# A change to a kernel

A Trainium2 kernel in raw Bass. Each change is traced through the code before it is run; then its result is given, and at the end why.

## The inputs

From the reference program:

~~~python
kernel_name = 'mk_seq_preln_d1_jaxref_r4_785af5'
~~~

The reference program's inputs, by name, type and shape:

~~~text
L0_attn_x: float32 [32, 512, 256]
L0_attn_Wq: float32 [256, 256]
L0_attn_Wk: float32 [256, 256]
L0_attn_Wv: float32 [256, 256]
L0_attn_Wu: float32 [256, 256]
L0_attn_bu: float32 [256]
L0_ffn_W_r: float32 [256, 256]
L0_ffn_W_k: float32 [256, 256]
L0_ffn_W_v: float32 [256, 256]
L0_ffn_mu_r: float32 [256]
L0_ffn_mu_k: float32 [256]
~~~

## The kernel

This version passes the check below. Parts that the changes do not touch are left out, as marked.

~~~python
from contextlib import ExitStack
import concourse.bass as bass
from concourse import mybir
ALU = mybir.AluOpType
ACT = mybir.ActivationFunctionType
AX = mybir.AxisListType
F32 = mybir.dt.float32
F32R = mybir.dt.float32r
BF16 = mybir.dt.bfloat16
P = 128
B, T, C = 32, 512, 256
H, D = 16, 16
HALF = D // 2
CB = C // P
TC = T // P
GH = 4
NG = H // GH
UNITS = NG * TC
SCORES = UNITS * GH
LEAD = 7
COPIES = 3
SROWS = COPIES * D
MROWS = 2
PAIRS = H // 2
VW = D + 1
SLOTS = 2
EPS = 1e-5
FIRST, LAST = -3, B + 1
LOOP_FROM, LOOP_PAIRS = 2, 13
CONSTS = 7
LOOP_TO = LOOP_FROM + 2 * LOOP_PAIRS
class Seq:
    def __init__(self, add, i=None):
        self.add, self.i = add, i
    def plus(self, d):
        return Seq(self.add + d, self.i)
    def active(self):
        return self.i is not None or 0 <= self.add < B
    def index(self, eng):
        return self.add if self.i is None else eng.snap(self.i * 2 + self.add)
    def has(self, per, n):
        return self.i is not None or per * self.add + n > 0
    def count(self, per, n):
        if self.i is None:
            return min(max(per * self.add + n, 0), per * B)
        assert per * self.add + n > 0
        return self.i * (2 * per) + (per * self.add + n)
def layer_kernel(nc, x, wq, wk, wv, wu, bu, w_r, w_k, w_v, mu_r, mu_k, cos_t, sin_t, out):
    scratch = nc.dram_tensor("parts_scratch", [2, 2, 2 * D, H * T], F32)
    with ExitStack() as ctx:
        def sb(name, shape, dt=F32):
            return ctx.enter_context(nc.sbuf_tensor(name, shape, dt))
        def sem(name):
            return ctx.enter_context(nc.semaphore(name))
        ident = sb("ident", [P, P])
        WEIGHTS = ("q", "k", "v", "u", "r", "fk", "fv")
# ... lines 57 to 63 left out
        q_st = [sb(f"q_st{n}", [P, PAIRS, T], F32R) for n in range(2)]
        k_st = [sb(f"k_st{n}", [P, PAIRS, T], F32R) for n in range(2)]
        v_ext = [sb(f"v_ext{n}", [P, TC, H * VW + 32 - VW]) for n in range(2)]
        probs = sb("probs", [P, SLOTS, GH, T])
        xn = sb("xn", [P, TC, C])
        xnT_hi = sb("xnT_hi", [P, CB, T], F32R)
        xnT_lo = sb("xnT_lo", [P, CB, T], F32R)
# ... lines 71 to 101 left out
        st_ps = ctx.enter_context(nc.psum_tensor("st_ps", [P, 2, T], F32))
        s_ps = ctx.enter_context(nc.psum_tensor("s_ps", [P, 2, T], F32))
        pv_ps = ctx.enter_context(nc.psum_tensor("pv_ps", [P, 2, T], F32))
        d_ps = ctx.enter_context(nc.psum_tensor("d_ps", [P, 2, T], F32))
        w_qk_in, w_in, c_in, ident_ok, const_ok = sem("w_qk_in"), sem("w_in"), sem("c_in"), sem("ident_ok"), sem("const_ok")
        wT_ready, w_hi_done, wT_done = sem("wT_ready"), sem("w_hi_done"), sem("wT_done")
        x_in, xres_in, parts_out, stack_in = sem("x_in"), sem("xres_in"), sem("parts_out"), sem("stack_in")
        mrow_in, attn_in, out_stored = sem("mrow_in"), sem("attn_in"), sem("out_stored")
        st_ready, s_ready, pv_done = sem("st_ready"), sem("s_ready"), sem("pv_done")
        xT_ready, qk_ready, v_ready = sem("xT_ready"), sem("qk_ready"), sem("v_ready")
        mt_ready, wu_ready, yT_ready = sem("mt_ready"), sem("wu_ready"), sem("yT_ready")
        k_ready, r_ready, o_ready = sem("k_ready"), sem("r_ready"), sem("o_ready")
        exp_done, xn_done, xnT_done = sem("exp_done"), sem("xn_done"), sem("xnT_done")
        v_done, hi_done = sem("v_done"), sem("hi_done")
        yn_done, ynT_done = sem("yn_done"), sem("ynT_done")
        xnT_split = sem("xnT_split")
        r_hi_done, r_lo_done = sem("r_hi_done"), sem("r_lo_done")
        f_hi_done, f_lo_done = sem("f_hi_done"), sem("f_lo_done")
        a_hi_done, a_lo_done = sem("a_hi_done"), sem("a_lo_done")
        relu_done, tanh_done = sem("relu_done"), sem("tanh_done")
        max_done, msplit = sem("max_done"), sem("msplit")
        ln1_stat, ln2_stat = sem("ln1_stat"), sem("ln2_stat")
        ln1_scale, ln2_scale = sem("ln1_scale"), sem("ln2_scale")
        norm_step, attn_done = sem("norm_step"), sem("attn_done")
        res_done, gated = sem("res_done"), sem("gated")
        qk_done, rope_step = sem("qk_done"), sem("rope_step")
        sub2 = sem("sub2")
        bu_added, diff_done, shift_done = sem("bu_added"), sem("diff_done"), sem("shift_done")
        ksq_done, out_done = sem("ksq_done"), sem("out_done")
        dve_passed, sp_passed = sem("dve_passed"), sem("sp_passed")
        JOBS = [("O", -2, 1, gated, 2, 2), ("V", 1, 0, v_done, 2, 1), ("M", 0, 1, msplit, 8, 4),
                ("V", 1, 1, v_done, 2, 2), ("XT", 2, 0, xnT_split, 2, 1), ("XT", 2, 1, xnT_split, 2, 2),
                ("WU", -1, 0, res_done, 2, 1), ("WU", -1, 1, res_done, 2, 2), ("M", 0, 2, msplit, 8, 6),
                ("Q", 2, 0, qk_done, 4, 1), ("Q", 2, 1, qk_done, 4, 2),
                ("YT", -1, 0, ynT_done, 2, 1), ("YT", -1, 1, ynT_done, 2, 2),
                ("K", 2, 0, qk_done, 4, 3), ("M", 0, 3, msplit, 8, 8), ("K", 2, 1, qk_done, 4, 4),
                ("FK", -1, 0, relu_done, 2, 1), ("FK", -1, 1, relu_done, 2, 2),
                ("R", -1, 0, tanh_done, 2, 1), ("M", 1, 0, msplit, 8, 2), ("R", -1, 1, tanh_done, 2, 2),
                ("O", -1, 0, gated, 2, 1)]
        assert len(JOBS) % 2 == 0
        NUMBER = {(name, n): k for k, (name, _, n, *_) in enumerate(JOBS)}
        BANK = {job: k % 2 for job, k in NUMBER.items()}
        DENSE = ["O1", "V0", "V1", "XT", "WU0", "WU1", "Q0", "Q1", "YT", "K0", "K1", "FK0", "FK1", "R0", "R1", "O0"]
        MAX_T = {1: (0, 1), 5: (0, 2), 9: (0, 3), 13: (1, 0)}
        def bank_reader(b, n):
            while True:
                n -= 2
                if n < 0:
                    n += len(JOBS)
                    b = b.plus(-1)
                if b.i is None and b.add < FIRST:
                    return None
                _, d, _, done, per, k = JOBS[n]
                if b.plus(d).active():
                    return done, b.plus(d).count(per, k)
        def weight_bank(w):
            return (d_ps, st_ps, s_ps, pv_ps)[w // 2][:, w % 2, :]
        def steps(eng, body, first=FIRST):
            for b in range(first, LOOP_FROM):
                body(Seq(b), b % 2)
            with eng.Fori(0, LOOP_PAIRS) as i:
                for par in range(2):
                    body(Seq(LOOP_FROM + par, i), par)
            for b in range(LOOP_TO, LAST + 1):
                body(Seq(b), b % 2)
        def first(s):
            return s.i is None and s.add == 0
        def head_at(p):
            return PAIRS * (p % 2) + p // 2
        def row_max_at(b, u, j):
            n = GH * (u + LEAD) + j
            return (b, n) if n < SCORES else (b.plus(1), n - SCORES)
        def max_place(n):
            pair, half, qc = n // 8, 1 - n % 2, n % 8 // 2
            return half, pair, qc
        block = ctx.enter_context(nc.Block())
        @block.sync
        def _(sp):
            sp.dma_start(xn[:, :, :], x[0].rearrange("(c p) d -> p c d", p=P)).then_inc(x_in, 16)
            for w, src in enumerate((wq, wk, wv, wu, w_r, w_k, w_v)):
                dst, src = probs[:, w // GH, w % GH, :], src.rearrange("(o p) c -> p o c", p=P)
                if WEIGHTS[w] != "u":
                    sp.dma_start(dst.rearrange("p (o c) -> p o c", o=CB), src).then_inc(w_qk_in if w < 2 else w_in, 16)
                    continue
                for e in range(2):
                    for o in range(CB):
                        sp.dma_start(dst.rearrange("p (o i e c) -> p o i e c", o=CB, i=CB, e=2)[:, :, o, e, :],
                                     src.rearrange("p o (e i c) -> p o e i c", e=2, i=CB)[:, :, e, o, :]).then_inc(w_in, 16)
            sp.dma_start(cos_sb[:, :], cos_t).then_inc(c_in, 16)
            sp.dma_start(sin_sb[:, :], sin_t).then_inc(c_in, 16)
            sp.dma_start(bu_sb[:, :], bu.rearrange("(a c) -> a c", a=1).to_broadcast([P, C])).then_inc(c_in, 16)
            for n, mu in enumerate((mu_r, mu_k)):
                for o in range(CB):
                    sp.dma_start(mu_sb[:, n, o:o + 1],
                                 mu[o * P:(o + 1) * P].rearrange("(p a) -> p a", a=1)).then_inc(c_in, 16)
            def carry_wait(b):
                if b.i is not None:
                    sp.sem_inc(sp_passed, 1)
            def step(b, par):
                def store_out():
                    s = b.plus(-2)
                    if s.active():
                        n = s.index(sp)
                        sp.wait_ge(out_done, s.count(2, 2))
                        carry_wait(b)
                        sp.dma_start(out[n].rearrange("(c p) d -> p c d", p=P),
                                     gate[:, :, :]).then_inc(out_stored, 16)
                def load_stacks(go):
                    s = b.plus(1)
                    if not s.active():
                        return
                    if go == 0:
                        sp.wait_ge(parts_out, s.count(32, 32))
                        carry_wait(b)
                        if b.plus(-1).has(SCORES, SCORES):
                            sp.wait_ge(st_ready, b.plus(-1).count(SCORES, SCORES))
                    n = 1 - par
                    for half in range(2):
                        row, cols = 64 * half, slice(half * PAIRS * T, (half + 1) * PAIRS * T)
                        src_q, src_k = scratch[n, 0][:, cols], scratch[n, 1][:, cols]
                        twice = bass.AP(src_q.tensor, src_q.offset, [[H * T, D], [0, 2], [1, PAIRS * T]])
                        both = bass.AP(src_k.tensor, src_k.offset, [[H * T, D], [D * H * T, 2], [1, PAIRS * T]])
                        if go == 0:
                            pieces = ((q_st[n], row, 2 * D, twice), (k_st[n], row, 2 * D, both))
                        else:
                            pieces = ((q_st[n], row + 2 * D, D, src_q[D:2 * D]), (k_st[n], row + 2 * D, D, src_k[0:D]))
                        for dst, at, count, src in pieces:
                            sp.dma_start(dst[at:at + count, :, :].bitcast(F32).rearrange("p h t -> p (h t)"),
                                         src).then_inc(stack_in, 16)
                def move_attn(s, g):
                    if not s.active():
                        return
                    sp.wait_ge(attn_done, s.count(4, g + 1))
                    carry_wait(b)
                    if g == 0:
                        if s.plus(-1).has(2, 2):
                            sp.wait_ge(wu_ready, s.plus(-1).count(2, 2))
                    for j in range(GH):
                        row = P * (g // 2) + 64 * (j % 2) + D * (2 * (g % 2) + j // 2)
                        sp.dma_start(attnT[row % P:row % P + D, row // P, :],
                                     attn[32 * j:32 * j + D, :]).then_inc(attn_in, 16)
                def move_max(s, g):
                    if not s.active():
                        return
                    sp.wait_ge(msplit, s.count(8, 2 * g + 2))
                    dst = q_st[(s.add) % 2]
                    for half in range(2):
                        for m in range(MROWS):
                            row = 64 * half + SROWS + m
                            sp.dma_start(dst[row:row + 1, 2 * g:2 * g + 2, :].bitcast(F32)
                                         .rearrange("p h (c t) -> p (h c) t", c=TC),
                                         mparts[half * 2 * TC:(half + 1) * 2 * TC, m, :].bitcast(F32)).then_inc(mrow_in, 16)
                def load_residual():
                    if b.active():
                        n = b.index(sp)
                        if b.plus(-2).has(2, 2):
                            sp.wait_ge(out_done, b.plus(-2).count(2, 2))
                        carry_wait(b)
                        sp.dma_start(y[par][:, :, :], x[n].rearrange("(c p) d -> p c d", p=P)).then_inc(xres_in, 16)
                def load_x():
                    s = b.plus(3)
                    if s.active():
                        n = s.index(sp)
                        sp.wait_ge(xT_ready, b.plus(2).count(2, 2))
                        carry_wait(b)
                        sp.dma_start(xn[:, :, :], x[n].rearrange("(c p) d -> p c d", p=P)).then_inc(x_in, 16)
                def store_parts(s, half, t):
                    if s.active():
                        sp.wait_ge(sub2, s.count(2, t + 1))
                        carry_wait(b)
                        if s.plus(-2).has(128, 128):
                            sp.wait_ge(stack_in, s.plus(-2).count(128, 128))
                        sp.dma_start(scratch[half, t].rearrange("(k r i) (h c) -> (i h) (k r) c", k=2, r=2, h=H),
                                     parts[:, t, :, :, :].bitcast(F32).rearrange("p k r c -> p (k r) c")).then_inc(parts_out, 16)
                move_attn(b.plus(-1), 3)
                move_max(b, 1)
                store_out()
                store_parts(b.plus(1), 1 - par, 1)
                load_stacks(0)
                load_x()
                load_residual()
                move_max(b, 2)
                load_stacks(1)
                move_attn(b, 0)
                move_max(b, 3)
                move_attn(b, 1)
                move_max(b.plus(1), 0)
                move_attn(b, 2)
                store_parts(b.plus(2), par, 0)
            steps(sp, step, FIRST + 1)
            sp.wait_ge(out_stored, 16 * B)
        @block.gpsimd
        def _(pool):
            nc.gpsimd.memset(ident[:, :], 0.0).then_inc(ident_ok, 1)
            pool.wait_ge(ident_ok, 1)
            nc.gpsimd.affine_select(out=ident[:, :], in_=ident[:, :], compare_op=ALU.not_equal, fill=1.0, base=0,
                                    pattern=[[-1, P]], channel_multiplier=1).then_inc(ident_ok, 1)
            pool.wait_ge(ident_ok, 2)
            nc.gpsimd.memset(mhalf[:, :], -0.5).then_inc(const_ok, 1)
            pool.wait_ge(const_ok, 1)
            def step(b, par):
                def finish():
                    s = b.plus(-2)
                    if s.active():
                        for n in range(2):
                            pool.wait_ge(gated, s.count(2, n + 1))
                            t = gate[:, 2 * n:2 * n + 2, :]
                            nc.gpsimd.tensor_tensor(t, t, y[par][:, 2 * n:2 * n + 2, :], ALU.add).then_inc(out_done, 1)
                def add_bu():
                    s = b.plus(-1)
                    if s.active():
                        pool.wait_ge(xres_in, s.count(16, 16))
                        nc.gpsimd.tensor_tensor(y[1 - par][:, :, :], y[1 - par][:, :, :],
                                                bu_sb[:, :].rearrange("p (a c) -> p a c", a=1)
                                                .to_broadcast([P, TC, C]), ALU.add).then_inc(bu_added, 1)
                def rope_mults(t, r):
                    s = b.plus(2)
                    if s.active() and not first(s):
                        k = 6 * t + 2 * r
                        pool.wait_ge(qk_done, s.count(4, 2 * t + r + 1))
                        if r == 0:
                            if s.plus(-1).has(32, 32):
                                pool.wait_ge(parts_out, s.plus(-1).count(32, 32))
                            nc.gpsimd.tensor_tensor(rot[:, t, 1, :], rope_t[:, 0, :], sin_sb[:, :],
                                                    ALU.mult).then_inc(rope_step, 1)
                            nc.gpsimd.tensor_tensor(rot[:, t, 0, :], rope_t[:, 0, :], cos_sb[:, :],
                                                    ALU.mult).then_inc(rope_step, 1)
                        else:
                            pool.wait_ge(rope_step, s.count(12, k))
                            nc.gpsimd.tensor_tensor(rope_t[:, 0, :], rope_t[:, 1, :], cos_sb[:, :],
# ... lines 332 to 335 left out
                def rope_sums(t):
                    s = b.plus(2)
                    if s.active() and not first(s):
                        pool.wait_ge(rope_step, s.count(12, 6 * t + 3))
                        nc.gpsimd.tensor_tensor(rot[:, t, 1, :], rot[:, t, 1, :], rope_t[:, 0, :],
                                                ALU.add).then_inc(rope_step, 1)
                        pool.wait_ge(rope_step, s.count(12, 6 * t + 4))
                        nc.gpsimd.tensor_tensor(rot[:, t, 0, :], rot[:, t, 0, :], rope_t[:, 1, :],
                                                ALU.subtract).then_inc(rope_step, 1)
                def low_parts(t):
                    s = b.plus(2)
                    if s.active() and not first(s):
                        pool.wait_ge(hi_done, s.count(2, t + 1))
                        nc.gpsimd.tensor_tensor(parts[:, t, 1, :, :], rot[:, t, :, :], parts[:, t, 0, :, :],
                                                ALU.subtract).then_inc(sub2, 1)
                def difference(o):
                    s = b.plus(-1)
                    if s.active():
                        pool.wait_ge(ynT_done, s.count(2, o + 1))
                        if s.plus(-1).has(2, o + 1):
                            pool.wait_ge(r_lo_done, s.plus(-1).count(2, o + 1))
                        nc.gpsimd.tensor_tensor(xrT[:, o, :], ynT[:, o, 1:T + 1], ynT[:, o, 0:T],
                                                ALU.subtract).then_inc(diff_done, 1)
                def low_r(o):
                    s = b.plus(-1)
                    if s.active():
                        pool.wait_ge(r_hi_done, s.count(2, o + 1))
                        nc.gpsimd.tensor_tensor(r_lo[:, o, :], xrT[:, o, :], r_hi[:, o, :],
                                                ALU.subtract).then_inc(r_lo_done, 1)
                def low_a(o):
                    s = b.plus(-1)
                    if s.active():
                        pool.wait_ge(a_hi_done, s.count(2, o + 1))
                        nc.gpsimd.tensor_tensor(f_lo[:, o, :], attnT[:, o, :], f_hi[:, o, :],
                                                ALU.subtract).then_inc(a_lo_done, 1)
                def low_f(k, o):
                    s = b.plus(-1)
                    if s.active():
                        pool.wait_ge(f_hi_done, s.count(4, 2 * k + o + 1))
                        nc.gpsimd.tensor_tensor(f_lo[:, o, :], mixT[:, o, :], f_hi[:, o, :],
                                                ALU.subtract).then_inc(f_lo_done, 1)
                def scales(s, n, stat, scale, ve, mean, rs, nm):
                    if s.active():
                        a, z = 2 * n, 2 * n + 2
                        pool.wait_ge(stat, s.count(6, 3 * n + 3))
                        nc.gpsimd.tensor_tensor(rs[:, a:z], ve[:, a:z], mhalf[:, :], ALU.pow).then_inc(scale, 1)
                        pool.wait_ge(scale, s.count(4, 2 * n + 1))
                        nc.gpsimd.tensor_tensor(nm[:, a:z], mean[:, a:z], rs[:, a:z], ALU.mult).then_inc(scale, 1)
                def square(o):
                    s = b.plus(-1)
                    if s.active():
                        pool.wait_ge(relu_done, s.count(2, o + 1))
                        nc.gpsimd.tensor_tensor(mixT[:, o, :], mixT[:, o, :], mixT[:, o, :], ALU.mult).then_inc(ksq_done, 1)
# ... lines 389 to 405 left out
                low_r(1)
                scales(b.plus(3), 0, ln1_stat, ln1_scale, ve1, mean1, rs1, nm1)
                low_parts(0)
                square(1)
                low_f(1, 0)
                low_f(1, 1)
                scales(b.plus(3), 1, ln1_stat, ln1_scale, ve1, mean1, rs1, nm1)
                rope_sums(1)
                low_parts(1)
            step(Seq(FIRST), FIRST % 2)
            for n in range(2):
                pool.wait_ge(const_ok, 3 * n + 1)
                nc.gpsimd.memset(v_ext[n][:, :, :], 1.0).then_inc(const_ok, 1)
                for half in range(2):
                    pool.wait_ge(const_ok, 3 * n + 2 + half)
                    nc.gpsimd.memset(k_st[n][64 * half + 32:64 * half + 64, :, :].bitcast(F32), 1.0).then_inc(const_ok, 1)
            pool.wait_ge(const_ok, 7)
            nc.gpsimd.memset(ynT[:, :, 0:1], 0.0).then_inc(const_ok, 1)
            pool.wait_ge(const_ok, 8)
            pool.wait_ge(c_in, 16 * CONSTS)
            steps(pool, step, FIRST + 1)
        @block.scalar
        def _(act):
            def step(b, par):
                def v_evac(n):
                    s = b.plus(1)
                    if s.active():
                        act.wait_ge(v_ready, s.count(2, n + 1))
                        if b.plus(-1).has(UNITS, UNITS):
                            act.wait_ge(pv_done, b.plus(-1).count(UNITS, UNITS))
                        nc.scalar.activation(
                            v_ext[1 - par][:, 2 * n:2 * n + 2, 0:H * VW].rearrange("p c (h d) -> p c h d", h=H)[:, :, :, 0:D],
                            d_ps[:, BANK["V", n], :].rearrange("p (c h d) -> p c h d", c=2, h=H), ACT.Copy).then_inc(v_done, 1)
                def xT_evac(n):
                    s = b.plus(2)
                    if s.active():
                        act.wait_ge(xT_ready, s.count(2, n + 1))
                        if s.plus(-1).has(2, 2):
                            act.wait_ge(v_ready, s.plus(-1).count(2, 2))
                        nc.scalar.activation(xnT_hi[:, n, :], d_ps[:, BANK["XT", n], :], ACT.Copy).then_inc(xnT_done, 1)
                def yT_evac(n):
                    s = b.plus(-1)
                    if s.active():
                        act.wait_ge(yT_ready, s.count(2, n + 1))
                        if s.plus(-1).has(4, 4):
                            act.wait_ge(shift_done, s.plus(-1).count(4, 4))
                        if b.has(NG, 1):
                            act.wait_ge(attn_done, b.count(NG, 1))
                        nc.scalar.activation(ynT[:, n, 1:T + 1], d_ps[:, BANK["YT", n], :], ACT.Copy).then_inc(ynT_done, 1)
                def norm1(c):
                    s = b.plus(2)
                    if s.active():
                        act.wait_ge(ln1_scale, s.count(4, 2 * (c // 2) + 2))
                        nc.scalar.activation(xn[:, c, :], xn[:, c, :], ACT.Identity, scale=rs1[:, c:c + 1],
                                             bias=nm1[:, c:c + 1]).then_inc(xn_done, 1)
                def norm2(n):
                    s = b.plus(-1)
                    if s.active():
                        act.wait_ge(ln2_scale, s.count(4, 2 * n + 2))
                        if s.plus(-1).has(4, 4):
                            act.wait_ge(f_lo_done, s.plus(-1).count(4, 4))
                        for c in (2 * n, 2 * n + 1):
                            nc.scalar.activation(yn[:, c, :], y[1 - par][:, c, :], ACT.Identity, scale=rs2[:, c:c + 1],
                                                 bias=nm2[:, c:c + 1]).then_inc(yn_done, 1)
                def qk_evac(t, r):
                    s = b.plus(2)
                    if s.active():
                        act.wait_ge(qk_ready, s.count(4, 2 * t + r + 1))
                        if s.has(12, 6 * t):
                            act.wait_ge(rope_step, s.count(12, 6 * t))
                        nc.scalar.activation(rope_t[:, r, :], d_ps[:, BANK["QK"[t], r], :],
                                             ACT.Copy).then_inc(qk_done, 1)
                def high(t):
                    s = b.plus(2)
                    if s.active():
                        act.wait_ge(rope_step, s.count(12, 6 * t + 6))
                        nc.scalar.activation(parts[:, t, 0, :, :], rot[:, t, :, :], ACT.Copy).then_inc(hi_done, 1)
                def relu(n):
                    s = b.plus(-1)
                    if s.active():
                        act.wait_ge(k_ready, s.count(2, n + 1))
                        act.wait_ge(f_lo_done, s.count(4, n + 1))
                        nc.scalar.activation(mixT[:, n, :], d_ps[:, BANK["FK", n], :], ACT.Relu).then_inc(relu_done, 1)
                def high_r(o):
                    s = b.plus(-1)
                    if s.active():
                        act.wait_ge(shift_done, s.count(4, 3 + o))
                        if s.plus(-1).has(2, 2):
                            act.wait_ge(r_ready, s.plus(-1).count(2, 2))
                        nc.scalar.activation(r_hi[:, o, :], xrT[:, o, :], ACT.Copy).then_inc(r_hi_done, 1)
                def high_a(o):
                    s = b.plus(-1)
                    if s.active():
                        act.wait_ge(attn_in, s.count(64 * NG, 64 * 2 * (o + 1)))
                        if s.plus(-1).has(2, 2):
                            act.wait_ge(o_ready, s.plus(-1).count(2, 2))
                        nc.scalar.activation(f_hi[:, o, :], attnT[:, o, :], ACT.Copy).then_inc(a_hi_done, 1)
                def high_f(k, o):
                    s = b.plus(-1)
                    if not s.active():
                        return
                    if k == 0:
                        act.wait_ge(shift_done, s.count(4, 1 + o))
                        act.wait_ge(wu_ready, s.count(2, 2))
                    else:
                        act.wait_ge(ksq_done, s.count(2, o + 1))
                        act.wait_ge(k_ready, s.count(2, 2))
                    nc.scalar.activation(f_hi[:, o, :], mixT[:, o, :], ACT.Copy).then_inc(f_hi_done, 1)
                def tanh(n):
                    s = b.plus(-1)
                    if s.active():
                        act.wait_ge(r_ready, s.count(2, n + 1))
                        if s.has(16, 0):
                            act.wait_ge(out_stored, s.count(16, 0))
                        nc.scalar.activation(gate[:, 2 * n:2 * n + 2, :].rearrange("p c d -> p (c d)"),
                                             d_ps[:, BANK["R", n], :], ACT.Tanh, scale=0.5).then_inc(tanh_done, 1)
                extras = {(0, 0): [(norm1, 0)], (0, 2): [(norm1, 1)],
                          (1, 2): [(high_a, 0)], (1, 3): [(v_evac, 0)],
                          (2, 0): [(norm1, 2)], (2, 1): [(norm1, 3)], (2, 3): [(v_evac, 1)],
                          (3, 1): [(high_a, 1)], (3, 2): [(xT_evac, 0)], (3, 3): [(xT_evac, 1)],
                          (6, 0): [(norm2, 0)], (6, 3): [(qk_evac, 0, 0)],
                          (7, 2): [(norm2, 1)], (7, 3): [(qk_evac, 0, 1)], (8, 2): [(yT_evac, 0)],
                          (8, 3): [(yT_evac, 1)], (9, 3): [(qk_evac, 1, 0)], (10, 0): [(high_f, 0, 0)],
                          (10, 1): [(high_f, 0, 1)], (11, 1): [(high, 0)], (10, 3): [(qk_evac, 1, 1)],
                          (11, 0): [(high_r, 0)], (11, 3): [(relu, 0)], (12, 0): [(high_r, 1)],
                          (12, 3): [(relu, 1)], (13, 1): [(high_f, 1, 0)], (13, 3): [(tanh, 0)],
                          (14, 0): [(high_f, 1, 1)], (14, 3): [(tanh, 1)],
                          (15, 2): [(high, 1)]}
                for u in range(UNITS):
                    for j in range(GH):
                        if b.active():
                            n = GH * u + j
                            act.wait_ge(st_ready, b.count(SCORES, n + 1))
                            if j == 0:
                                if b.has(UNITS, u - SLOTS + 1):
                                    act.wait_ge(pv_done, b.count(UNITS, u - SLOTS + 1))
                            nc.scalar.activation(probs[:, u % SLOTS, j, :], st_ps[:, n % 2, :], ACT.Exp,
                                                 scale=float(D) ** -0.5).then_inc(exp_done, 1)
                        for f, *args in extras.get((u, j), []):
                            f(*args)
            steps(act, step)
        @block.vector
        def _(dve):
            def turned_weight(w, name):
                dve.wait_ge(wT_ready, w + 1)
                src = weight_bank(w).rearrange("p (o i c) -> p o i c", o=CB, i=CB)
                scale = 0.5 if name == "fv" else 1.0
                def places(tile):
                    for o in range(CB):
                        for i in range(CB):
                            if name in ("q", "k"):
                                yield (src[:, o, i, :].rearrange("p (h i r) -> p r i h", i=HALF, r=2),
                                       tile[:, i, :].rearrange("p (r i h) -> p r i h", r=2, h=H)[:, :, :, o * 8:o * 8 + 8])
                            else:
                                yield src[:, o, i, :], tile[:, i, o * P:(o + 1) * P]
                for block, dst in places(w_hi[name]):
                    nc.vector.tensor_scalar(dst, block, scale, None, ALU.mult).then_inc(w_hi_done, 1)
                dve.wait_ge(w_hi_done, 4 * w + 4)
                for (block, dst), (_, high) in zip(places(w_lo[name]), places(w_hi[name])):
                    for r in range(2) if name in ("q", "k") else (slice(None),):
                        ins = nc.vector.scalar_tensor_tensor(out=dst[:, r], in0=block[:, r], scalar=scale,
                                                             in1=high[:, r], op0=ALU.mult, op1=ALU.subtract)
                ins.then_inc(wT_done, 1)
            def step(b, par):
                def row_max(u, qc):
                    s, n = row_max_at(b, u, qc)
                    if s.active():
                        half, pair, chunk = max_place(n)
                        col = GH * TC * (pair // 2) + 2 * TC * half + TC * (pair % 2) + chunk
                        dve.wait_ge(s_ready, s.count(SCORES, n + 1))
                        nc.vector.tensor_reduce(mx[:, col:col + 1], s_ps[:, n % 2, :], AX.X, ALU.max).then_inc(max_done, 1)
                def split_max(s, g, half):
                    if not s.active():
                        return
                    m = d_ps[0:GH * TC, BANK["M", g], 0:P]
                    if half == 0:
                        dve.wait_ge(mt_ready, s.count(4, g + 1))
                        if s.has(64 * NG, 64 * g):
                            dve.wait_ge(mrow_in, s.count(64 * NG, 64 * g))
                        nc.vector.tensor_scalar(mparts[:, 0, :], m, -1.0, None, ALU.mult).then_inc(msplit, 1)
                    else:
                        dve.wait_ge(msplit, s.count(8, 2 * g + 1))
                        nc.vector.scalar_tensor_tensor(out=mparts[:, 1, :], in0=m, scalar=-1.0, in1=mparts[:, 0, :],
                                                       op0=ALU.mult, op1=ALU.subtract).then_inc(msplit, 1)
                def normalise(s, g, stage):
                    if not s.active():
                        return
                    blocks = sums.rearrange("p (k r) -> p k r", r=32)
                    if stage == 0:
                        dve.wait_ge(pv_done, s.count(UNITS, TC * (g + 1)))
                        if s.has(NG, g):
                            dve.wait_ge(attn_done, s.count(NG, g))
                        if g == 1 and s.plus(-1).has(4, 4):
                            dve.wait_ge(shift_done, s.plus(-1).count(4, 4))
                        nc.vector.transpose(sums, pv_ps[:, g % 2, :]).then_inc(norm_step, 1)
# ... lines 601 to 612 left out
                def residual(n):
                    s = b.plus(-1)
                    if not s.active():
                        return
                    if n == 0:
                        dve.wait_ge(bu_added, s.count(1, 1))
                    dve.wait_ge(wu_ready, s.count(2, n + 1))
                    t = y[1 - par][:, 2 * n:2 * n + 2, :].rearrange("p c d -> p (c d)")
                    nc.vector.tensor_tensor(t, d_ps[:, BANK["WU", n], :], t, ALU.add).then_inc(res_done, 1)
                def layer_stats(s, n, stage, done, src, stats, mv, ve, nm, used):
                    a, z = 2 * n, 2 * n + 2
                    chunks, per, k = range(a, z), 6, 3 * n
# ... lines 625 to 637 left out
                    nc.vector.tensor_scalar(ve[:, a:z], mv[:, a:z, 1], EPS, None, ALU.add)
                    nc.vector.tensor_scalar(nm[:, a:z], mv[:, a:z, 0], -1.0, None, ALU.mult).then_inc(done, 1)
                def stats1_of(n, stage):
                    s = b.plus(3)
                    if s.active():
                        if stage == 0:
                            dve.wait_ge(x_in, s.count(16, 16))
                        layer_stats(s, n, stage, ln1_stat, xn, stats1, mv1, ve1, mean1, xn_done)
                def stats2_of(n, stage):
                    s = b.plus(-1)
                    if s.active():
                        if stage == 0:
                            dve.wait_ge(res_done, s.count(2, n + 1))
                        layer_stats(s, n, stage, ln2_stat, y[1 - par], stats2, mv2, ve2, mean2, yn_done)
                def split_xnT(n):
                    s = b.plus(2)
                    if s.active():
                        dve.wait_ge(xnT_done, s.count(2, n + 1))
                        nc.vector.tensor_tensor(xnT_lo[:, n, :], d_ps[:, BANK["XT", n], :], xnT_hi[:, n, :],
                                                ALU.subtract).then_inc(xnT_split, 1)
                def shift(n, o):
                    s = b.plus(-1)
                    if not s.active():
                        return
                    if n == 1:
                        dve.wait_ge(diff_done, s.count(2, o + 1))
                        dve.wait_ge(yT_ready, s.count(2, 2))
                    dst = (xrT, mixT)[n]
                    nc.vector.scalar_tensor_tensor(out=dst[:, o, :], in0=xrT[:, o, :], in1=ynT[:, o, 0:T],
                                                   scalar=mu_sb[:, n, o:o + 1], op0=ALU.mult,
                                                   op1=ALU.add).then_inc(shift_done, 1)
                def gate_v(s, n):
                    if s.active():
                        dve.wait_ge(o_ready, s.count(2, n + 1))
                        dve.wait_ge(tanh_done, s.count(2, n + 1))
                        t = gate[:, 2 * n:2 * n + 2, :].rearrange("p c d -> p (c d)")
                        nc.vector.scalar_tensor_tensor(out=t, in0=t, scalar=1.0, in1=d_ps[:, BANK["O", n], :],
                                                       op0=ALU.add, op1=ALU.mult).then_inc(gated, 1)
                def first_rope(t):
                    if not first(b.plus(2)):
# ... lines 678 to 686 left out
                    nc.vector.tensor_tensor(rope_t[:, 1, :], rope_t[:, 1, :], sin_sb[:, :], ALU.mult).then_inc(rope_step, 1)
                    nc.vector.tensor_tensor(rot[:, t, 1, :], rot[:, t, 1, :], rope_t[:, 0, :], ALU.add).then_inc(rope_step, 1)
                    dve.wait_ge(rope_step, k + 4)
                    nc.vector.tensor_tensor(rot[:, t, 0, :], rot[:, t, 0, :], rope_t[:, 1, :],
                                            ALU.subtract).then_inc(rope_step, 1)
                def first_low(t):
                    if not first(b.plus(2)):
                        return
                    dve.wait_ge(hi_done, t + 1)
                    nc.vector.tensor_tensor(parts[:, t, 1, :, :], rot[:, t, :, :], parts[:, t, 0, :, :],
                                            ALU.subtract).then_inc(sub2, 1)
# ... lines 698 to 736 left out
        def _(pe):
# ... lines 738 to 748 left out
            pe.wait_ge(wT_done, 2)
            def step(b, par):
                def score_T(u, j):
                    if not b.active():
# ... lines 753 to 758 left out
                    if b.has(SCORES, n - 1):
                        pe.wait_ge(exp_done, b.count(SCORES, n - 1))
                    nc.tensor.matmul(st_ps[:, n % 2, :],
                                     k_st[par][row:row + SROWS + MROWS, slot, c * P:(c + 1) * P],
                                     q_st[par][row:row + SROWS + MROWS, slot, :], start=True, stop=True).then_inc(st_ready, 1)
                def score(u, j):
                    s, n = row_max_at(b, u, j)
# ... lines 766 to 769 left out
                    if n == 0:
                        pe.wait_ge(stack_in, s.count(128, 128))
                        if first(s):
                            pe.wait_ge(wT_done, 7)
                    if s.has(SCORES, n - 1):
                        pe.wait_ge(max_done, s.count(SCORES, n - 1))
                    nc.tensor.matmul(s_ps[:, n % 2, :], q_st[at][row:row + SROWS, slot, qc * P:(qc + 1) * P],
                                     k_st[at][row:row + SROWS, slot, :], start=True, stop=True).then_inc(s_ready, 1)
                def values(s, half, u):
                    if not s.active():
                        return
                    g, c = divmod(u, TC)
                    pe.wait_ge(exp_done, s.count(SCORES, GH * (u + 1)))
                    if u == 0:
                        pe.wait_ge(v_done, s.count(2, 2))
# ... lines 785 to 791 left out
                def open_bank(name, n):
                    free = bank_reader(b, NUMBER[name, n])
                    if free is not None:
                        pe.wait_ge(free[0], free[1])
                    return d_ps[:, BANK[name, n], :]
                def row_max_T(s, g):
                    if not s.active():
                        return
                    pe.wait_ge(max_done, s.count(SCORES, GH * TC * (g + 1)))
                    w = GH * TC
                    bank = open_bank("M", g)
                    nc.tensor.transpose(bank[0:w, 0:P], mx[:, g * w:(g + 1) * w], ident[:, :]).then_inc(mt_ready, 1)
                def turn(s, name, n, src, src_done, done):
                    if not s.active():
                        return
                    bank = open_bank(name, n)
                    pe.wait_ge(src_done, s.count(4, 4))
                    for c in range(TC):
                        ins = nc.tensor.transpose(bank[:, c * P:(c + 1) * P], src[:, c, n * P:(n + 1) * P], ident[:, :])
                    ins.then_inc(done, 1)
                def products(bank, w, x, first, last):
                    for k, (a, z) in enumerate(((0, 0), (0, 1), (1, 0))):
                        ins = nc.tensor.matmul(bank, w[a], x[z], start=first and k == 0, stop=last and k == 2)
                    return ins
                def channel_rows(s, name, n, i, w, src, src_done, per, k, done):
                    if not s.active():
                        return
                    bank = open_bank(name, n) if i == 0 else d_ps[:, BANK[name, n], :]
                    if i == 0:
                        pe.wait_ge(src_done, s.count(per, k))
                    ins = products(bank, [t[:, i, n * P:(n + 1) * P] for t in w], [t[:, i, :] for t in src],
                                   i == 0, i == CB - 1)
                    if i == CB - 1:
                        ins.then_inc(done, 1)
                def token_rows(s, name, n, m, w, src, src_done, per, k, done):
                    if not s.active():
                        return
# ... lines 829 to 838 left out
                def weight(name):
                    return w_hi[name], w_lo[name]
# ... lines 841 to 879 left out
_INS = ["L0_attn_x", "L0_attn_Wq", "L0_attn_Wk", "L0_attn_Wv", "L0_attn_Wu", "L0_attn_bu",
        "L0_ffn_W_r", "L0_ffn_W_k", "L0_ffn_W_v", "L0_ffn_mu_r", "L0_ffn_mu_k"]
def kernel(**inputs):
# ... lines 883 to 885 left out
    half = C // 2
    theta = (np.float32(1.0) / np.float32(10000.0) ** (np.arange(half, dtype=np.float32) / np.float32(half))).astype(np.float32)
    angle = np.arange(T, dtype=np.float32)[None, :] * theta[:, None]
    order = np.arange(half).reshape(H, HALF).T.reshape(-1)
# ... lines 890 to 892 left out
    for name, a in [(n, inputs[n]) for n in _INS] + list(tables.items()):
        a = np.ascontiguousarray(a)
        arrays[f"in_{name}_dram"] = a
        args.append(nc.dram_tensor(f"in_{name}_dram", a.shape, mybir.dt.from_np(a.dtype), kind="ExternalInput").ap())
    args.append(nc.dram_tensor("out_0_dram", (B, T, C), F32, kind="ExternalOutput").ap())
# ... lines 898 to 901 left out
~~~

## The check

Each version is built for the chip and then run in the instruction-level simulator with its race detector on. The run must end, and the outputs must be finite and agree with the reference within bounds. A version can fail by a data race, a semaphore race, a deadlock, NaN or inf, wrong values, a read of memory that it has not written, or a refusal by the build. The simulator fills memory that was never written with NaN and refuses most reads of bytes that still belong to an earlier tile. The race detector takes semaphore waits and drains, with what follows from them, as order. Queue order serves between TensorE's matmuls and transposes, except in the row-tile case below; on another engine it does not order a compute instruction's write after an earlier compute instruction's read, whatever the distance. It also counts as data races, when nothing orders them, two engines on one PSUM bank and 32-partition quadrant, reads included; two matmuls from different row tiles of one tiling mode into one bank and quadrant; and two Pool instructions in which different Q7 cores both read or both write the same 16 partitions, the cores being counted from each operand's start partition. A wait on an engine's compute instruction covers its earlier compute instructions. Most reads of SBUF or PSUM bytes last written under another tensor's name are refused, padding included.

## Change 1, to the kernel above

~~~diff
--- before.py
+++ after.py
@@ -128,7 +128,7 @@
         sub2 = sem("sub2")
         bu_added, diff_done, shift_done = sem("bu_added"), sem("diff_done"), sem("shift_done")
         ksq_done, out_done = sem("ksq_done"), sem("out_done")
-        dve_passed, sp_passed = sem("dve_passed"), sem("sp_passed")
+        dve_passed, sp_passed, act_passed = sem("dve_passed"), sem("sp_passed"), sem("act_passed")
         JOBS = [("O", -2, 1, gated, 2, 2), ("V", 1, 0, v_done, 2, 1), ("M", 0, 1, msplit, 8, 4),
                 ("V", 1, 1, v_done, 2, 2), ("XT", 2, 0, xnT_split, 2, 1), ("XT", 2, 1, xnT_split, 2, 2),
                 ("WU", -1, 0, res_done, 2, 1), ("WU", -1, 1, res_done, 2, 2), ("M", 0, 2, msplit, 8, 6),
@@ -206,28 +206,6 @@
                         carry_wait(b)
                         sp.dma_start(out[n].rearrange("(c p) d -> p c d", p=P),
                                      gate[:, :, :]).then_inc(out_stored, 16)
-                def load_stacks(go):
-                    s = b.plus(1)
-                    if not s.active():
-                        return
-                    if go == 0:
-                        sp.wait_ge(parts_out, s.count(32, 32))
-                        carry_wait(b)
-                        if b.plus(-1).has(SCORES, SCORES):
-                            sp.wait_ge(st_ready, b.plus(-1).count(SCORES, SCORES))
-                    n = 1 - par
-                    for half in range(2):
-                        row, cols = 64 * half, slice(half * PAIRS * T, (half + 1) * PAIRS * T)
-                        src_q, src_k = scratch[n, 0][:, cols], scratch[n, 1][:, cols]
-                        twice = bass.AP(src_q.tensor, src_q.offset, [[H * T, D], [0, 2], [1, PAIRS * T]])
-                        both = bass.AP(src_k.tensor, src_k.offset, [[H * T, D], [D * H * T, 2], [1, PAIRS * T]])
-                        if go == 0:
-                            pieces = ((q_st[n], row, 2 * D, twice), (k_st[n], row, 2 * D, both))
-                        else:
-                            pieces = ((q_st[n], row + 2 * D, D, src_q[D:2 * D]), (k_st[n], row + 2 * D, D, src_k[0:D]))
-                        for dst, at, count, src in pieces:
-                            sp.dma_start(dst[at:at + count, :, :].bitcast(F32).rearrange("p h t -> p (h t)"),
-                                         src).then_inc(stack_in, 16)
                 def move_attn(s, g):
                     if not s.active():
                         return
@@ -251,20 +229,6 @@
                             sp.dma_start(dst[row:row + 1, 2 * g:2 * g + 2, :].bitcast(F32)
                                          .rearrange("p h (c t) -> p (h c) t", c=TC),
                                          mparts[half * 2 * TC:(half + 1) * 2 * TC, m, :].bitcast(F32)).then_inc(mrow_in, 16)
-                def load_residual():
-                    if b.active():
-                        n = b.index(sp)
-                        if b.plus(-2).has(2, 2):
-                            sp.wait_ge(out_done, b.plus(-2).count(2, 2))
-                        carry_wait(b)
-                        sp.dma_start(y[par][:, :, :], x[n].rearrange("(c p) d -> p c d", p=P)).then_inc(xres_in, 16)
-                def load_x():
-                    s = b.plus(3)
-                    if s.active():
-                        n = s.index(sp)
-                        sp.wait_ge(xT_ready, b.plus(2).count(2, 2))
-                        carry_wait(b)
-                        sp.dma_start(xn[:, :, :], x[n].rearrange("(c p) d -> p c d", p=P)).then_inc(x_in, 16)
                 def store_parts(s, half, t):
                     if s.active():
                         sp.wait_ge(sub2, s.count(2, t + 1))
@@ -277,11 +241,7 @@
                 move_max(b, 1)
                 store_out()
                 store_parts(b.plus(1), 1 - par, 1)
-                load_stacks(0)
-                load_x()
-                load_residual()
                 move_max(b, 2)
-                load_stacks(1)
                 move_attn(b, 0)
                 move_max(b, 3)
                 move_attn(b, 1)
@@ -427,6 +387,45 @@
         @block.scalar
         def _(act):
             def step(b, par):
+                def carry_wait():
+                    if b.i is not None:
+                        act.sem_inc(act_passed, 1)
+                def load_stacks(go):
+                    s = b.plus(1)
+                    if not s.active():
+                        return
+                    if go == 0:
+                        act.wait_ge(parts_out, s.count(32, 32))
+                        carry_wait()
+                        if b.plus(-1).has(SCORES, SCORES):
+                            act.wait_ge(st_ready, b.plus(-1).count(SCORES, SCORES))
+                    n = 1 - par
+                    for half in range(2):
+                        row, cols = 64 * half, slice(half * PAIRS * T, (half + 1) * PAIRS * T)
+                        src_q, src_k = scratch[n, 0][:, cols], scratch[n, 1][:, cols]
+                        twice = bass.AP(src_q.tensor, src_q.offset, [[H * T, D], [0, 2], [1, PAIRS * T]])
+                        both = bass.AP(src_k.tensor, src_k.offset, [[H * T, D], [D * H * T, 2], [1, PAIRS * T]])
+                        if go == 0:
+                            pieces = ((q_st[n], row, 2 * D, twice), (k_st[n], row, 2 * D, both))
+                        else:
+                            pieces = ((q_st[n], row + 2 * D, D, src_q[D:2 * D]), (k_st[n], row + 2 * D, D, src_k[0:D]))
+                        for dst, at, count, src in pieces:
+                            act.dma_start(dst[at:at + count, :, :].bitcast(F32).rearrange("p h t -> p (h t)"),
+                                         src).then_inc(stack_in, 16)
+                def load_residual():
+                    if b.active():
+                        n = b.index(act)
+                        if b.plus(-2).has(2, 2):
+                            act.wait_ge(out_done, b.plus(-2).count(2, 2))
+                        carry_wait()
+                        act.dma_start(y[par][:, :, :], x[n].rearrange("(c p) d -> p c d", p=P)).then_inc(xres_in, 16)
+                def load_x():
+                    s = b.plus(3)
+                    if s.active():
+                        n = s.index(act)
+                        act.wait_ge(xT_ready, b.plus(2).count(2, 2))
+                        carry_wait()
+                        act.dma_start(xn[:, :, :], x[n].rearrange("(c p) d -> p c d", p=P)).then_inc(x_in, 16)
                 def v_evac(n):
                     s = b.plus(1)
                     if s.active():
@@ -531,6 +530,11 @@
                           (12, 3): [(relu, 1)], (13, 1): [(high_f, 1, 0)], (13, 3): [(tanh, 0)],
                           (14, 0): [(high_f, 1, 1)], (14, 3): [(tanh, 1)],
                           (15, 2): [(high, 1)]}
+                extras.setdefault((2, 2), []).append((load_stacks, 0))
+                extras.setdefault((4, 2), []).append((load_stacks, 1))
+                if b.i is not None or b.add != FIRST:
+                    extras.setdefault((6, 1), []).append((load_x,))
+                extras.setdefault((9, 1), []).append((load_residual,))
                 for u in range(UNITS):
                     for j in range(GH):
                         if b.active():
~~~

### Trace

**Step 1. The hunks in order.**
- Sems: a new semaphore `act_passed`.
- SP helpers: `load_stacks`, `load_residual` and `load_x` leave SP. They touch `q_st`, `k_st`, `y`, `xn`, `scratch`, and `stack_in`, `xres_in`, `x_in`.
- SP order: the four calls go. Remaining are `move_attn(b-1,3)`, `move_max(b,1)`, `store_out`, `store_parts(b+1,..,1)`, `move_max(b,2)`, `move_attn(b,0)` and the rest.
- ACT: the same three bodies, with `act` as issuer and a `carry_wait()` that increments `act_passed`.
- ACT `extras`: `load_stacks(0)` at (2,2), `load_stacks(1)` at (4,2), `load_x` at (6,1) except for `FIRST`, `load_residual` at (9,1).

**Step 2. Legality and names.** Is a DMA from ACT allowed with these operands? The Trainium skill's DMA page makes SP and ACT the two HWDGE issuers; the copies neither cast nor accumulate (`bitcast(F32)` on both kinds). A `q_st` piece has 32 partitions of 8·512·4 = 16 KiB, so descriptors are few. `par` is a parameter of ACT's `step`, and `scratch` is in the outer scope. `f(*args)` with `(load_x,)` calls with no argument. The keys (2,2), (4,2), (6,1), (9,1) hold nothing earlier. `act_passed` has no waiter and reaches 3·26 = 78. `index(act)` snaps on the engine whose loop owns `i`.

**Step 3. First and last trips.** ACT starts at b = -3, where SP started at -2. At -3, `load_stacks` has s = -2 and `load_residual` has b = -3: inactive. `load_x` would have s = 0, which SP already loaded; `b.add != FIRST` excludes it. At -2, `load_x` takes s = 1 after `xT_ready` for 0, count 2. At b = 28 it takes 31; at 29, s = 32 is inactive. Stacks: b = -1 loads 0 and b = 30 loads 31. Residuals: 0 to 31. Each sequence is loaded once.

**Step 4. `xn`.** Can the load overwrite data that ACT's own `norm1` is still using? Issue order on ACT would not prevent it. The wait is `xT_ready` at count 2 of b+2; PE's `turn` waits for `xn_done` count 4 before it reads `xn`, and the increment follows the reads. Both the ACT writes and the PE reads have ended. The stats reads precede `norm1` through `ln1_scale`. The increments of `x_in` come from SP once and then ACT, yet each new one follows the consumer's wait through this chain.

**Step 5. `y` and `xres_in`.** `y[par]` was last read by `finish` for b-2, and `out_done` count 2 of b-2 is waited for. ACT's earlier `norm2` reads lie behind it: `yn_done`, YT, the mixes, R and O, `gated`, `out_done`. Could load b raise `xres_in` while `add_bu` still waits for b-1? ACT reaches (9,1) after `norm2` at (6,0), which waits for `ln2_scale` of b-1. That follows `res_done`, which follows `bu_added`, which follows the wait on `xres_in`. The wait has passed before the next increment is issued.

**Step 6. Stacks and `stack_in`.** Eight DMAs of 16 give 128, as `count(128,128)` expects. `st_ready` of b-1, count 64, covers the PE reads of slot 1-par. Could load b+1 increment before load b is fully waited for? By (2,2) with b active, ACT has waited for `st_ready` of b at 11. On PE the score with n = 0 of b, which waits for `stack_in` of b, was issued at u = 9 of step b-1 (9+7 = 16), before those. Ordered. At b = -1 there is no earlier load.

**Step 7. `k_st` memset against the first load.** Pool sets rows 32 to 63 of each half to 1.0 after `step(Seq(FIRST))`. The first stack load is at b = -1. ACT at (0,0) of that step runs `norm1(0)`, waiting for `ln1_scale` of sequence 1, which Pool produces in step -2, after the memsets and their `const_ok` waits. So the DMA to rows 32 to 47 comes later than the memset.

**Step 8. What SP lost.** `move_max(b+1,0)` writes rows 48 and 49 of `q_st[1-par]`, where SP used to have waited for `st_ready` of b-1 itself. It now has `msplit` of b+1, count 2. That follows `mt_ready`, `max_done`, `s_ready`, then PE scores of b+1 that waited for `stack_in`, raised by DMAs issued after ACT's `st_ready` wait. The chain is complete. The stack pieces end at row 47, so the two queues touch different rows. `store_parts` overwrites `scratch` with its own wait for `stack_in` of s-2, so the reader moving to ACT changes nothing there.

**Step 9. Can ACT stop for ever at (2,2)?** It waits for `parts_out` 32 of b+1, so SP must reach `store_parts(b+1,..,1)`. Before it stand three waits.
- `move_attn(b-1,3)` needs `attn_done` 4 of b-1. `high_a(1)` at (3,1) already needs that transfer, and its exponentials belong to b-1.
- `move_max(b,1)` needs `msplit` 4 of b, hence 32 maxima; n = 31 falls at u = 0, j = 3. `MAX_T` puts M1 at unit 1.
- `store_out` needs `out_done` of b-2, after O1, which is job 0 and whose bank M1 reuses.

With ACT halted after exp n = 10, `exp_done` allows score_T up to n = 12, so PE can complete the work up to the start of unit 3. V1, evacuated at (2,3), is not needed for M1, as M1 is earlier in `JOBS`. `sub2` of b+1 comes from `low_parts(1)` at the end of Pool's step b-1, fed by `high(1)` at (15,2) of step b-1. No printed edge points back to ACT beyond (2,2). The exact DVE and Pool slots of `normalise`, `split_max` and `finish` are left out.

**Step 10. The other ACT waits.** `load_stacks(1)` adds none, and (4,2) precedes u = 9, where PE wants 128. `load_x` at (6,1) waits for XT, which `xT_evac` at (3,3) already needed. `load_residual` waits for `out_done` of b-2, which the `store_out` before the stack store has already required when the stack load is active; at b = 31, where it is not, the same early O1 work supplies it.

Could DVE wait for `x_in` of b+3 before it serves something ACT needs at or before (6,1)? The printed Pool order places `scales(b+3,0)` after `low_r(1)`, hence after `high_r` at (12,0), which points to late statistics. The DVE slot of `stats1_of` itself is left out, so this stays a residual doubt.

**Step 11. Weighing.** No printed race was found: the moved loads keep the waits they had on SP, and the waits SP lost follow transitively. The riskiest new access is the stack load into `q_st`/`k_st` from ACT, closed by `act.wait_ge(st_ready, b.plus(-1).count(SCORES, SCORES))`. The remaining risk is a cycle through ACT's in-order waits in slots not printed, and that would be a deadlock. The forecast is a pass.

Verdict before the run: it passes the check (chance of passing: 77 in 100).

### Result

The version passed the check. It also gave the right result on a Trainium2 chip.

## Why change 1 passed

A near version failed with a data race:

~~~text
RaceCondition: Single-core race (core 0)
WRITE(xn) without proper synchronization with prior op WRITE(xn) that updates x_in to 16, but this WRITE only waited on x_in >= 0. Both are SDMA packets (numbered per (queue, engine) ring, over the whole run, in the order their producers registered them): prior is packets on HWDGE queue of SP (qSPDynamicHW) engines 0,1,2,3,4,5,6,7,8,9,10,11,12,13,14,15 (#0 on engine 0); current is packets on HWDGE queue of Activation (qActDynamicHW) engines 0,1,2,3,4,5,6,7,8,9,10,11,12,13,14,15 (#0 on engine 0): different DMA queues, and nothing but a waited semaphore orders packets across queues. Remedy: wait [cut]
[cut]
~~~

From that version to this one:

~~~diff
--- before.py
+++ after.py
@@ -533,5 +533,6 @@
                 extras.setdefault((2, 2), []).append((load_stacks, 0))
                 extras.setdefault((4, 2), []).append((load_stacks, 1))
-                extras.setdefault((6, 1), []).append((load_x,))
+                if b.i is not None or b.add != FIRST:
+                    extras.setdefault((6, 1), []).append((load_x,))
                 extras.setdefault((9, 1), []).append((load_residual,))
                 for u in range(UNITS):
~~~

The easiest place to break was the first trip of `load_x`. ACT's `steps(act, step)` starts at `FIRST` = -3, whereas SP's started at `FIRST + 1`. At b = -3, `s = b.plus(3)` is sequence 0, which is active, and SP has already loaded it with `sp.dma_start(xn[:, :, :], x[0]...)`. The only wait there is `act.wait_ge(xT_ready, b.plus(2).count(2, 2))`; for b+2 = -1 the count is max(2·(-1)+2, 0) = 0, so it holds nothing back.

The line that keeps it right is `if b.i is not None or b.add != FIRST:`, which drops `load_x` from that one step. The near version differs only in lacking it. Its message fits exactly: two WRITEs of `xn`, the prior on SP's queue raising `x_in` to 16, the current the first packet on ACT's queue, with `x_in` waited only to 0. The deciding rule is in the message: "nothing but a waited semaphore orders packets across queues". The DMA page of the Trainium skill likewise leaves completion semaphores as the only order between DMAs.

From b = -2 on, the wait is for 2 or more `xT_ready` increments, which follow the `norm1` writes and PE reads of the previous sequence.

The trace in hindsight. The forecast was right. Step 3 decided it: it names sequence 0 as already loaded by SP and quotes the exclusion of `FIRST`, the very line the near version lacks. Step 4 closes the later `xn` loads through `xT_ready`; recounted, b = -2 waits for 2. Step 5's `xres_in` chain and step 6's 8·16 = 128 hold, as does 9+7 = 16 units.

Steps 9 and 10 rested in part on left-out slots of `normalise`, `split_max`, `finish` and `stats1_of`; the pass settles that doubt about a deadlock in the simulator, and the chip run gave the right result too.

To carry over. When a DMA moves to another engine's loop, compare the two loops' first steps: a trip the old loop never ran may repeat a preloaded transfer with a wait whose clamped count is 0.
